# A change to a kernel

A Trainium2 kernel in Tile for eight cores. Each change is traced through the code before it is run; then its result is given, and at the end why.

## The inputs

From the reference program:

~~~python
kernel_name = 'mk_seq_preln_d1_jaxref_r4_86093f'
~~~

The reference program's inputs, by name, type and shape, before any split over the cores:

~~~text
L0_attn_hidden_states: bfloat16 [2, 2048, 256]
L0_attn_Wq: bfloat16 [256, 256]
L0_attn_bq: bfloat16 [256]
L0_attn_Wk: bfloat16 [256, 256]
L0_attn_bk: bfloat16 [256]
L0_attn_Wv: bfloat16 [256, 256]
L0_attn_bv: bfloat16 [256]
L0_attn_Ws: bfloat16 [256, 256]
L0_attn_bs: bfloat16 [256]
L0_ffn_Wg: bfloat16 [256, 8]
L0_ffn_bg: bfloat16 [8]
L0_ffn_W1: bfloat16 [8, 256, 1024]
L0_ffn_b1: bfloat16 [8, 1024]
L0_ffn_W2: bfloat16 [8, 1024, 256]
L0_ffn_b2: bfloat16 [8, 256]
~~~

## The kernel

This version passes the check below.

~~~python
import numpy as np
import concourse.bass as bass
from concourse import mybir
from concourse.masks import make_identity
from concourse.kernels.custom_comms.mesh import tile_mesh_allgather_device
BF = mybir.dt.bfloat16
F32 = mybir.dt.float32
I32 = mybir.dt.int32
AF = mybir.ActivationFunctionType
ALU = mybir.AluOpType
AX = mybir.AxisListType
ET = mybir.EngineType
EPS = 1e-5
LIMIT = 60.0
NE = 8
CAP = 64
def input_shard_spec():
    return {"L0_attn_hidden_states": (None, ("core_a", "core_b", "hbm"), None)}
def kernel(tc, ins, outs):
    nc = tc.nc
    x = ins["L0_attn_hidden_states"]
    out = outs[0]
    V, S, T, G, SY = nc.vector, nc.scalar, nc.tensor, nc.gpsimd, nc.sync
    from contextlib import ExitStack
    es = ExitStack()
    const = es.enter_context(tc.sbuf_pool(name="const", bufs=1))
    work = es.enter_context(tc.sbuf_pool(name="work", bufs=2))
    ppool = es.enter_context(tc.sbuf_pool(name="probs", bufs=4))
    psC = es.enter_context(tc.psum_pool(name="psC", bufs=1))
    psM = es.enter_context(tc.psum_pool(name="psM", bufs=1))
    psS = es.enter_context(tc.psum_pool(name="psS", bufs=3))
    wide, turn, rot = [True], [0], [2]
    def misc(shape, dt=F32):
        turn[0] = (turn[0] + 1) % rot[0]
        if wide[0] and turn[0]:
            return psS.tile(shape, dt, tag="sc", name="scm")
        return psM.tile(shape, dt, tag="m", name="m")
    def score_tile(shape=(128, 2, 512), dt=F32):
        return psS.tile(list(shape), dt, tag="sc", name="sc")
    es.enter_context(tc.manual_schedule(engines={ET.PE, ET.Activation, ET.SP}))
    def after(inst, other, cls=mybir.DependencyClass.NoSync):
        tc.add_manual_dep(
            inst.ins, other.ins.name,
            mybir.DependencyInfo(cls, mybir.DependencyReason.DATA),
            reason="keeps the first exchange ahead")
    wraw = {}
    raws = work.tile([128, 4, 2, 256], BF, tag="h", name="raws", bufs=2)
    xt = [const.tile([128, 2, 256], BF, name=f"xt{b}") for b in range(2)]
    def load_x(b):
        SY.dma_start(out=xt[b][:], in_=x[b].rearrange("(p j) d -> p j d", j=2))
    def load_w(n, eng):
        t = raws[:, len(wraw)]
        eng.dma_start(out=t, in_=ins["L0_attn_" + n].rearrange("(a p) e -> p a e", p=128))
        wraw[n] = t
    load_x(0)
    load_w("Wk", S)
    ident = const.tile([128, 128], BF, name="ident")
    identf = const.tile([128, 128], F32, name="identf")
    make_identity(nc, ident[:])
    KA = const.tile([128, 4, 8, 256], BF, name="KA")
    VA = const.tile([128, 4, 8, 2, 8, 18], BF, name="VA")
    Kg = [KA[:, i] for i in range(4)]
    Vg = [VA[:, i].rearrange("p r j h d -> p r (j h d)") for i in range(4)]
    NK = const.tile([128, 8, 2], F32, name="NK")
    cm = tc.collective(replica_groups=[list(range(8))], shared_outs=Kg + Vg + [NK[:]], sems=9)
    cc = cm.__enter__()
    vraw = const.tile([8, 128], BF, name="vraw")
    V.memset(vraw[:], 0.0)
    for i, n in enumerate(("L0_attn_bq", "L0_attn_bs")):
        G.dma_start(out=vraw[2 * i : 2 * i + 2, :], in_=ins[n].rearrange("(a p) -> a p", p=128))
    load_w("Wv", SY)
    bv_bc = const.tile([128, 256], BF, name="bv_bc")
    SY.dma_start(out=bv_bc[:], in_=ins["L0_attn_bv"][:].partition_broadcast(128))
    load_w("Wq", S)
    load_w("Ws", SY)
    load_x(1)
    hm = np.zeros((128, 20), np.float32)
    for p in range(128):
        hm[p, (p // 16) % 4] = 1.0
    hm[:, 4:12] = np.arange(8)
    for p in range(128):
        hm[p, 12 + p // 16] = 1.0
    hmask = const.tile([128, 20], F32, name="hmask")
    SY.dma_start(out=hmask[:], in_=nc.inline_tensor(hm, name="hm")[:])
    vl = [const.tile([128, 2, 2, 8, 18], BF, name=f"vl{b}") for b in range(2)]
    kl = [const.tile([128, 2, 256], BF, name=f"kl{b}") for b in range(2)]
    for b in range(2):
        V.memset(vl[b][:, :, :, :, 16:18], 1.0)
    hb = const.tile([128, 8], BF, name="hb")
    V.tensor_copy(hb[:], hmask[:, 12:20])
    w1 = const.tile([128, NE, 2, 1024], BF, name="w1")
    w2 = const.tile([128, NE, 8, 256], BF, name="w2")
    vecs = const.tile([128, 128], BF, name="vecs")
    bg_bc = const.tile([128, NE], BF, name="bg_bc")
    wg_bf = const.tile([128, 2, NE], BF, name="wg_bf")
    b2 = const.tile([NE, 256], BF, name="b2")
    pc = np.zeros((128, CAP + 128), np.float32)
    pc[:, :CAP] = np.arange(CAP) + 1
    pc[:, CAP:] = (np.arange(128)[:, None] < np.arange(128)[None, :])
    pcon = const.tile([128, CAP + 128], F32, name="pcon")
    tri = const.tile([128, 128], BF, name="tri")
    one = const.tile([128, 1], BF, name="one")
    V.memset(one[:], 1.0)
    iota = pcon[:, 0:CAP]
    wg = const.tile([128, 2, NE], F32, name="wg")
    def late_loads():
        SY.dma_start(out=vecs[0:64, :], in_=ins["L0_ffn_b1"].rearrange("e (c p) -> (e c) p", p=128))
        SY.dma_start(out=bg_bc[:], in_=ins["L0_ffn_bg"][:].partition_broadcast(128))
        SY.dma_start(out=wg_bf[:], in_=ins["L0_ffn_Wg"].rearrange("(a p) e -> p a e", p=128))
        SY.dma_start(out=b2[:], in_=ins["L0_ffn_b2"][:, :])
        after(G.tensor_copy(wg[:], wg_bf[:]), built[0])
        SY.dma_start(out=pcon[:], in_=nc.inline_tensor(pc, name="pc")[:])
        after(G.tensor_copy(tri[:], pcon[:, CAP:]), built[0])
    def weight_loads(behind):
        for e in range(NE):
            i = SY.dma_start(out=w1[:, e], in_=ins["L0_ffn_W1"][e].rearrange("(a p) f -> p a f", p=128))
            if e == 0:
                after(i, behind, mybir.DependencyClass.Sync)
        for e in range(NE):
            SY.dma_start(out=w2[:, e], in_=ins["L0_ffn_W2"][e].rearrange("(c p) d -> p c d", p=128))
    warm = const.tile([128, 1], F32, name="warm")
    epst = const.tile([128, 1], F32, name="epst")
    V.memset(warm[:], 1.0)
    V.memset(epst[:], EPS)
    S.activation(warm[:], warm[:], AF.Sqrt)
    mhalf = const.tile([128, 1], F32, name="mhalf")
    V.memset(mhalf[:], -0.5)
    def rstd_of(var, tag):
        ve = work.tile([128, 1], F32, tag=tag + "ve", name="ve")
        G.tensor_tensor(ve[:], var, epst[:], ALU.add)
        y = work.tile([128, 1], F32, tag=tag + "y", name="y")
        G.tensor_tensor(y[:], ve[:], mhalf[:], ALU.pow)
        return y
    xnT = [const.tile([128, 2, 256], BF, name=f"xnT{b}") for b in range(2)]
    lns = {}
    def ln_stats(b, j):
        if j == 0:
            lns[b] = work.tile([128, 2, 6], F32, tag="st", name="st")
        V.bn_stats(lns[b][:, j, :], xt[b][:, j, :])
    def ln(b):
        st = lns[b]
        mv = work.tile([128, 2, 2], F32, tag="mv", name="mv")
        for j in range(2):
            V.bn_aggr(mv[:, j, :], st[:, j, :])
        sd = work.tile([128, 2], F32, tag="sd", name="sd")
        rs = work.tile([128, 2], F32, tag="rs", name="rs")
        if b == 0:
            S.activation(sd[:], mv[:, :, 1], AF.Sqrt, bias=epst[:])
            V.reciprocal(rs[:], sd[:])
        else:
            G.tensor_tensor(sd[:], mv[:, :, 1], epst[:].to_broadcast([128, 2]), ALU.add)
            G.tensor_tensor(rs[:], sd[:], mhalf[:].to_broadcast([128, 2]), ALU.pow)
        return mv, rs
    def ln_apply(b, mv, rs):
        xn = work.tile([128, 2, 256], BF, tag="xn", name="xn")
        for j in range(2):
            V.tensor_scalar(xn[:, j, :], xt[b][:, j, :], mv[:, j, 0:1], rs[:, j : j + 1], ALU.subtract, ALU.mult)
        return xn
    def prep_tr(b, xn):
        ps = misc([128, 2, 256], BF)
        for j in range(2):
            for eb in range(2):
                T.transpose(ps[:, eb, j * 128 : (j + 1) * 128], xn[:, j, eb * 128 : (eb + 1) * 128], ident[:])
        (S.copy if b else V.tensor_copy)(xnT[b][:], ps[:])
    def prep_k(b, rts=(0, 1)):
        for rt in rts:
            ps = misc([128, 256])
            for eb in range(2):
                T.matmul(ps[:], wT["Wk"][:, eb, rt * 128 : (rt + 1) * 128], xnT[b][:, eb, :], start=eb == 0, stop=eb == 1)
            V.tensor_copy(kl[b][:, rt, :], ps[:])
    vps = {}
    def prep_v(b):
        ps = misc([128, 2, 256])
        for j in range(2):
            for eb in range(2):
                T.matmul(ps[:, j, :], xnT[b][:, eb, j * 128 : (j + 1) * 128], wT["Wv"][:, eb, :], start=eb == 0, stop=eb == 1)
        vps[b] = ps
    def prep_v_add(b, rt):
        ps = vps[b]
        V.tensor_tensor(vl[b][:, rt, :, :, 0:16], ps[:, :, rt * 128 : (rt + 1) * 128].rearrange("p j (h d) -> p j h d", d=16),
                        bv_bc[:, rt * 128 : (rt + 1) * 128].rearrange("p (h d) -> p h d", d=16).unsqueeze(1).to_broadcast([128, 2, 8, 16]), ALU.add)
    def exchange(i, dst, src):
        inc = cc.remote_dma_broadcast_einops(dst, src, remote_sem=cc.sems[i], repeat="R p f -> S p R f")
        cc.wait_inc(cc.sems[i], inc, acquire=[dst])
    def send_k(b, r):
        exchange(4 * b + r, Kg[2 * b + r], kl[b][:, r, :])
    def send_v(b, r):
        exchange(4 * b + 2 + r, Vg[2 * b + r], vl[b][:, r].rearrange("p j h d -> p (j h d)"))
    qx = {}
    thq = work.tile([128, 4, 2, 128], BF, tag="h", name="thq", bufs=2)
    def proj(n, c):
        ps = misc([128, 2, 128])
        for rt in range(2):
            for eb in range(2):
                T.matmul(ps[:, rt, :], wT[n][:, eb, rt * 128 : (rt + 1) * 128], xnT[c // 2][:, eb, (c % 2) * 128 : (c % 2 + 1) * 128], start=eb == 0, stop=eb == 1)
        return ps
    def prep_s(c):
        ps = proj("Ws", c)
        for rt in range(2):
            S.activation(thq[:, c, rt, :], ps[:, rt, :], AF.Tanh, bias=hbs[:, rt : rt + 1], scale=0.5)
    def prep_q(c):
        ps = proj("Wq", c)
        q1 = work.tile([128, 2, 128], BF, tag="q1", name="q1", bufs=1)
        s1 = work.tile([128, 2, 128], BF, tag="s1", name="s1", bufs=1)
        cs_ = slice(c * 128, (c + 1) * 128)
        for rt in range(2):
            V.tensor_scalar(q1[:, rt, :], ps[:, rt, :], bq[:, rt : rt + 1], None, ALU.add)
        V.tensor_scalar(s1[:], thq[:, c], 0.05, 1.0, ALU.mult, ALU.add)
        V.tensor_tensor(qs[:, :, cs_], q1[:], s1[:], ALU.mult)
    def build_qx(c):
        t = work.tile([128, 2, 4, 128], BF, tag="qx", name="qx", bufs=2)
        for j in range(4):
            last = V.tensor_scalar(t[:, :, j, :], qs[:, :, c * 128 : (c + 1) * 128], hmask[:, j : j + 1], None, ALU.mult)
        qx[c] = t
        return last
    built = []
    qs = const.tile([128, 2, 512], BF, name="qs")
    slow = const.tile([128, 64, 16], BF, name="slow")
    use = const.tile([128, 1], mybir.dt.uint16, name="use")
    V.memset(use[:], 0)
    V.memset(slow[:], 0.0)
    nk = const.tile([128, 2], F32, name="nk")
    got = []
    def guard_norms():
        sq = work.tile([128, 2, 2, 512], BF, tag="h", name="sq", bufs=2)
        ksq, qsq = [sq[:, 0, :, 256 * b : 256 * b + 256] for b in range(2)], sq[:, 1]
        for b in range(2):
            V.tensor_tensor(ksq[b], kl[b][:], kl[b][:], ALU.mult)
        V.tensor_tensor(qsq, qs[:], qs[:], ALU.mult)
        ps = misc([128, 2, 8, 8])
        for rt in range(2):
            for j in range(4):
                T.matmul(ps[:, 0, 4 * rt + j, :], ksq[j // 2][:, rt, (j % 2) * 128 : (j % 2 + 1) * 128], hb[:], start=True, stop=True)
                T.matmul(ps[:, 1, 4 * rt + j, :], qsq[:, rt, j * 128 : (j + 1) * 128], hb[:], start=True, stop=True)
        V.tensor_reduce(nk[:], ps[:].rearrange("p k a h -> p k (a h)"), AX.X, ALU.max)
        inc = cc.remote_dma_broadcast_einops(NK[:], nk[:], remote_sem=cc.sems[8], repeat="R p f -> S p R f")
        cc.wait_inc(cc.sems[8], inc, acquire=[NK[:]])
        cm.__exit__(None, None, None)
    flag = const.tile([1, 1], I32, name="flag")
    def guard_flag():
        g2 = work.tile([128, 2], F32, tag="g2", name="g2")
        got.append(V.tensor_reduce(g2[:], NK[:].rearrange("p r k -> p k r"), AX.X, ALU.max))
        ps = misc([1, 2, 128])
        for k in range(2):
            T.transpose(ps[:, k, :], g2[:, k : k + 1], identf[:])
        m = work.tile([1, 2], F32, tag="gm", name="gm")
        V.tensor_reduce(m[:], ps[:], AX.X, ALU.max)
        V.tensor_scalar(flag[:], m[:, 0:1], m[:, 1:2], (4.0 * LIMIT) ** 2, ALU.mult, ALU.is_le)
    def load_weights():
        load_wgb()
        weight_loads(got[0])
    def slow_rows(qf, scr, g, h, cj):
        p, pT = scr[:, 0].rearrange("p a f -> p (a f)"), scr[:, 1]
        at_ = bass.ds(g * 16 + cj * 8 + h, 1)
        q = qf[:, at_, :].rearrange("p a s -> p (a s)")
        mx = work.tile([128, 4], F32, tag="mx", name="mx", bufs=1)
        def scores(i):
            ps = misc([128, 512])
            T.matmul(ps[:], q, KA[:, bass.ds(g, 1), 2 * i : 2 * i + 2, :].rearrange("p a r f -> p (a r f)"), start=True, stop=True)
            return ps
        for i in range(4):
            V.tensor_reduce(mx[:, i : i + 1], scores(i)[:], AX.X, ALU.max)
        m1 = work.tile([128, 1], F32, tag="m1", name="m1", bufs=1)
        V.tensor_reduce(m1[:], mx[:], AX.X, ALU.max)
        nm = work.tile([128, 1], F32, tag="nm", name="nm", bufs=1)
        V.tensor_scalar(nm[:], m1[:], -0.25, None, ALU.mult)
        for i in range(4):
            S.activation(p[:, i * 512 : (i + 1) * 512], scores(i)[:], AF.Exp, bias=nm[:], scale=0.25)
        for a in range(2):
            pt = misc([128, 8, 128], BF)
            for i in range(8):
                T.transpose(pt[:, i, :], p[:, (8 * a + i) * 128 : (8 * a + i + 1) * 128], ident[:])
            V.tensor_copy(pT[:, 8 * a : 8 * a + 8, :], pt[:])
        ac = misc([128, 17])
        for i in range(16):
            v = VA[:, bass.ds(g, 1), i // 2, i % 2, bass.ds(h, 1), 0:17]
            T.matmul(ac[:], pT[:, i, :], v.rearrange("p a b d -> p (a b d)"), start=i == 0, stop=i == 15)
        rc = work.tile([128, 1], F32, tag="src", name="src", bufs=1)
        V.reciprocal(rc[:], ac[:, 16:17])
        V.tensor_scalar(slow[:, at_, :].rearrange("p a d -> p (a d)"), ac[:, 0:16], rc[:], None, ALU.mult)
    def guard():
        fast = nc.values_load(flag[0:1, 0:1], min_val=0, max_val=1)
        with tc.If(fast == 0):
            V.memset(use[:], 1)
            qf = work.tile([128, 64, 128], BF, tag="h", name="qf", bufs=2)
            scr = work.tile([128, 2, 16, 128], BF, tag="h", name="scr", bufs=2)
            qv = qf[:].rearrange("p (b r c h) s -> p r h b c s", b=2, r=2, c=2)
            for h in range(8):
                for rt in range(2):
                    V.tensor_scalar(qv[:, rt, h], qs[:, rt, :].rearrange("p (b c s) -> p b c s", b=2, c=2), hmask[:, 12 + h : 13 + h], None, ALU.mult)
            with tc.For_i(0, 4) as g:
                with tc.For_i(0, 8) as h:
                    with tc.For_i(0, 2) as cj:
                        slow_rows(qf, scr, g, h, cj)
    slots = [(c, g, j, rt) for c in range(4) for rt in range(2) for g in range(8) for j in range(2)]
    sc_tiles, p_tiles, accs = {}, {}, {}
    def emit_scores(k):
        c, g, j, rt = slots[k]
        ps = score_tile()
        for rg in range(2):
            sl = slice(64 * rg, 64 * rg + 64)
            T.matmul(ps[:, rg, :], KA[sl, 2 * (c // 2) + rt, g, j * 128 : (j + 1) * 128], qx[c][sl, rt, :, :], start=True, stop=True)
        sc_tiles[k] = ps
    def emit_exp(k):
        p = ppool.tile([128, 2, 512], BF, tag="p", name="p")
        S.activation(p[:], sc_tiles.pop(k)[:], AF.Exp, scale=0.25)
        p_tiles[k] = p
    def emit_ctx(k):
        c, g, j, rt = slots[k]
        if k % 32 == 0:
            accs[c] = psC.tile([128, 16, 17], F32, tag="acc", name="acc")
        p = p_tiles.pop(k)
        for rg in range(2):
            for jj in range(4):
                h = rt * 8 + rg * 4 + jj
                T.matmul(
                    accs[c][:, h, :],
                    p[:, rg, jj * 128 : (jj + 1) * 128],
                    VA[:, 2 * (c // 2) + rt, g, j, h - 8 * rt, 0:17],
                    start=(k % 32 == 0 and rg == 0 and jj == 0),
                    stop=(k % 32 == 31 and rg == 1 and jj == 3),
                    skip_group_check=True,
                )
    x2, x2n, x2b, xf, hpre, lg = {}, {}, {}, {}, {}, {}
    xm = const.tile([128, 4, 2, 128], BF, name="xm")
    wt = const.tile([128, 4, NE], F32, name="wt")
    acc = const.tile([128, 4, 256], F32, name="acc")
    sums = {}
    def post_copy(c):
        sums[c] = work.tile([128, 16, 17], F32, tag="xg", name="cs", bufs=1)
        V.tensor_copy(sums[c][:], accs.pop(c)[:])
    def post_norm(c):
        cs = accs.pop(3) if c == 3 else sums.pop(c)
        rc = work.tile([128, 16], F32, tag="rc", name="rc")
        V.reciprocal(rc[:], cs[:, :, 16])
        t = work.tile([128, 16, 16], F32, tag="x2", name="x2")
        V.tensor_tensor(t[:], cs[:, :, 0:16], rc[:].unsqueeze(2).to_broadcast([128, 16, 16]), ALU.mult)
        tf = t[:].rearrange("p h d -> p (h d)")
        sv = slow[:].rearrange("p (b r c h) d -> p b c r (h d)", b=2, r=2, c=2)
        V.copy_predicated(tf.rearrange("p (r x) -> p r x", r=2), use[:].unsqueeze(2).to_broadcast([128, 2, 128]), sv[:, c // 2, c % 2])
        V.tensor_tensor(tf, tf, xt[c // 2][:, c % 2, :], ALU.add)
        x2[c] = tf
        st = work.tile([128, 6], F32, tag="st2", name="st2")
        V.bn_stats(st[:], tf)
        mv = work.tile([128, 1, 2], F32, tag="mv2", name="mv2")
        V.bn_aggr(mv[:, 0, :], st[:])
        rs = rstd_of(mv[:, 0, 1:2], "m")
        n = work.tile([128, 256], F32, tag="x2n", name="x2n", bufs=1)
        V.tensor_scalar(n[:], tf, mv[:, 0, 0:1], rs[:, 0:1], ALU.subtract, ALU.mult)
        x2n[c] = n
        nb = work.tile([128, 256], BF, tag="x2b", name="x2b", bufs=4)
        G.tensor_copy(nb[:], n[:])
        x2b[c] = nb
    def post_tr(c):
        ps = misc([128, 2, 128])
        for eb in range(2):
            T.transpose(ps[:, eb, :], x2n[c][:, eb * 128 : (eb + 1) * 128], identf[:])
        f = work.tile([128, 2, 128], F32, tag="xf", name="xf", bufs=1)
        V.tensor_copy(f[:], ps[:])
        xf[c] = f
    wgb = const.tile([128, NE, 256], BF, name="wgb")
    wgd = nc.dram_tensor("wg_by_expert", [NE, 256], BF)
    def load_wgb():
        ps = misc([NE, 256], BF)
        for eb in range(2):
            T.transpose(ps[:, eb * 128 : (eb + 1) * 128], wg_bf[:, eb, :], ident[:])
        t = work.tile([NE, 256], BF, tag="h", name="wgt", bufs=2)
        V.tensor_copy(t[:], ps[:])
        i = SY.dma_start(out=wgd[:, :], in_=t[:])
        j = SY.dma_start(out=wgb[:], in_=wgd[:, :].partition_broadcast(128))
        after(j, i, mybir.DependencyClass.Sync)
    def gate_mm(c):
        l = work.tile([128, NE], F32, tag="l", name="l")
        if c == 3:
            ps = misc([128, NE])
            for eb in range(2):
                T.matmul(ps[:], xf[c][:, eb, :], wg[:, eb, :], start=eb == 0, stop=eb == 1)
            V.tensor_tensor(l[:], ps[:], bg_bc[:], ALU.add)
        else:
            for e in range(NE):
                d = work.tile([128, 256], F32, tag="gd", name="gd", bufs=1)
                V.scalar_tensor_tensor(d[:], x2n[c][:], 1.0, wgb[:, e, :], ALU.mult, ALU.mult, accum_out=l[:, e : e + 1])
            V.tensor_tensor(l[:], l[:], bg_bc[:], ALU.add)
        m8 = work.tile([128, 8], F32, tag="m8", name="m8")
        V.max(m8[:], l[:])
        nmd = work.tile([128, 1], F32, tag="nmd", name="nmd")
        V.tensor_scalar(nmd[:], m8[:, 0:1], m8[:, 1:2], -0.5, ALU.add, ALU.mult)
        ix = work.tile([128, 8], mybir.dt.uint32, tag="ix", name="ix")
        V.max_index(ix[:], m8[:], l[:])
        fx = work.tile([128, 2], F32, tag="fx", name="fx")
        V.tensor_copy(fx[:], ix[:, 0:2])
        mk = work.tile([128, NE], F32, tag="mk", name="mk")
        V.tensor_scalar(mk[:], hmask[:, 4:12], fx[:, 0:1], None, ALU.is_equal)
        mb = work.tile([128, NE], BF, tag="mb", name="mb")
        V.scalar_tensor_tensor(mb[:], hmask[:, 4:12], fx[:, 1:2], mk[:], ALU.is_equal, ALU.max)
        lg[c] = (l, nmd, mb)
    def gate_act(c):
        l, nmd, mb = lg[c]
        mk = work.tile([128, NE], F32, tag="mkh", name="mkh")
        G.tensor_scalar(mk[:], mb[:], 0.5, None, ALU.mult)
        ex = work.tile([128, NE], F32, tag="ex", name="ex")
        S.activation(ex[:], l[:], AF.Tanh, bias=nmd[:])
        V.scalar_tensor_tensor(wt[:, c], ex[:], 1.0, mk[:], ALU.add, ALU.mult)
    wbs = {}
    def post_b2(c):
        ps = misc([NE, 128])
        T.transpose(ps[:], wt[:, c], identf[:])
        wb = work.tile([NE, 128], BF, tag="wb", name="wb")
        V.tensor_copy(wb[:], ps[:])
        wbs[c] = wb
    def post_b2b(c):
        ps2 = misc([128, 256])
        T.matmul(ps2[:], wbs[c][:], b2[:], start=True, stop=True)
        V.tensor_tensor(acc[:, c], ps2[:], x2[c], ALU.add)
    obs = {}
    ob01 = const.tile([128, 2, 256], BF, name="ob01")
    pk, xg, hs, ST, ys = {}, {}, {}, {}, {}
    cnt = const.tile([1, 3 * NE], F32, name="cnt")
    cmax = const.tile([1, 2], F32, name="cmax")
    fits = const.tile([1, 1], I32, name="fits")
    def pack_rank(c):
        l, nmd, mb = lg[c]
        pp = misc([128, 2, NE])
        ps, ps2 = pp[:, 0], pp[0:1, 1]
        T.matmul(ps, tri[:], mb[:], start=True, stop=True)
        T.matmul(ps2, one[:], mb[:], start=True, stop=True)
        pos = work.tile([128, NE], F32, tag="pos", name="pos")
        V.scalar_tensor_tensor(pos[:], ps, 1.0, mb[:], ALU.add, ALU.mult)
        if c < 3:
            pack_slots(c, pos)
            V.tensor_copy(cnt[:, c * NE : c * NE + NE], ps2)
        else:
            V.tensor_reduce(cmax[:, 1:2], ps2, AX.X, ALU.max)
            V.tensor_scalar(fits[:], cmax[:, 1:2], cmax[:, 0:1], CAP + 0.5, ALU.max, ALU.is_le)
        if c == 2:
            V.tensor_reduce(cmax[:, 0:1], cnt[:], AX.X, ALU.max)
        return pos
    def pack_slots(c, pos):
        P = work.tile([128, NE, CAP], BF, tag="P", name="P", bufs=1)
        V.tensor_tensor(P[:], iota.unsqueeze(1).to_broadcast([128, NE, CAP]), pos[:].unsqueeze(2).to_broadcast([128, NE, CAP]), ALU.is_equal)
        pk[c] = P
    def pack_gather(c, ebs=(0, 1)):
        if 0 in ebs:
            xg[c] = work.tile([128, 2, NE * CAP], BF, tag="xg", name="xg", bufs=1)
        t = xg[c]
        for eb in ebs:
            ps = misc([128, NE * CAP])
            T.matmul(ps[:], x2b[c][:, eb * 128 : (eb + 1) * 128], pk[c][:].rearrange("p e s -> p (e s)"), start=True, stop=True)
            (S.copy if c == 3 and eb else V.tensor_copy)(t[:, eb, :], ps[:])
    Pwb = KA[:, 1, 4:8, :].rearrange("p a f -> p (a f)").rearrange("p (e c s) -> p e c s", e=NE, c=2)
    STb = KA[:, 1, 0:4, :].rearrange("p a f -> p (a f)").rearrange("p (e t) -> p e t", e=NE)
    def pack_weigh(c):
        w = Pwb[:, :, c, :] if c < 2 else work.tile([128, NE, CAP], BF, tag="Pw", name="Pw", bufs=1)[:]
        G.tensor_tensor(w, pk[c][:], wt[:, c].unsqueeze(2).to_broadcast([128, NE, CAP]), ALU.mult)
        return w
    def pack_back(c):
        w = pack_weigh(c)
        ps = misc([128, 4, 128], BF)
        for i in range(4):
            T.transpose(ps[:, i, :], w[:, 2 * i : 2 * i + 2, :].rearrange("p e s -> p (e s)"), ident[:])
        t = work.tile([128, 4, 128], BF, tag="ST", name="ST", bufs=2)
        V.tensor_copy(t[:], ps[:])
        ST[c] = t
    def pack_back_both(h):
        ps = misc([128, 4, 128], BF)
        for i in range(4):
            T.transpose(ps[:, i, :], Pwb[:, 4 * h + i].rearrange("p c s -> p (c s)"), ident[:])
        V.tensor_copy(STb[:, 4 * h : 4 * h + 4, :], ps[:])
    xp, twos = [], []
    last_add = [None]
    def w1_pack(c, e):
        if e == 0:
            if c % 2 == 0:
                two = work.tile([128, NE, 8, 2, CAP], BF, tag="h", name="hs", bufs=2)
                twos.append(two)
                hs[c], hs[c + 1] = two[:, :, :, 0], two[:, :, :, 1]
        if c < 3:
            ps = score_tile((128, 8, CAP)) if e > 5 and c == 2 else misc([128, 8, CAP])
        else:
            if e % 2 == 0:
                xp.append(score_tile((128, 2, 8, CAP)))
            ps = xp[-1][:, e % 2]
        for f in range(8):
            for eb in range(2):
                T.matmul(ps[:, f, :], w1[:, e, eb, f * 128 : (f + 1) * 128], xg[c][:, eb, e * CAP : (e + 1) * CAP], start=eb == 0, stop=eb == 1)
        if c < 3:
            V.tensor_tensor(hs[c][:, e], ps[:], b1T[:, e * 8 : e * 8 + 8].unsqueeze(2).to_broadcast([128, 8, CAP]), ALU.add)
        elif e % 2:
            last_add[0] = V.tensor_tensor(hs[c][:, e - 1 : e + 1].rearrange("p e f s -> p (e f) s"), xp[-1][:].rearrange("p e f s -> p (e f) s"),
                            b1T[:, e * 8 - 8 : e * 8 + 8].unsqueeze(2).to_broadcast([128, 16, CAP]), ALU.add)
    def gelu_pack(c, q, n=4, fs=slice(0, 8)):
        v = hs[c][:, n * q : n * q + n, fs]
        S.activation(v, v, AF.Gelu)
    def w2_pack(c, i):
        ps = misc([128, 256])
        for f in range(8):
            for q in range(2):
                T.matmul(ps[64 * q : 64 * q + 64, :], hs[c][:, 2 * i + q, f, :], w2[:, 2 * i + q, f, :], start=f == 0, stop=f == 7)
        y = work.tile([128, 256], BF, tag="ys", name="ys", bufs=6)
        V.tensor_copy(y[:], ps[:])
        ys[c, i] = y
    def gelu_both(e):
        v = twos[0][:, e]
        S.activation(v, v, AF.Gelu)
    def w2_both(e, then=None):
        ps = misc([128, 256])
        for f in range(8):
            T.matmul(ps[:], twos[0][:, e, f].rearrange("p c s -> p (c s)"), w2[:, e, f, :], start=f == 0, stop=f == 7)
        if then is not None:
            then()
        V.tensor_copy(KA[:, 0, e, :], ps[:])
    def scatter_both():
        ps = score_tile()[:, :, 0:256]
        for e in range(NE):
            for c in range(2):
                sl = slice(64 * c, 64 * c + 64)
                T.matmul(ps[:, c, :], STb[sl, e, :], KA[sl, 0, e, :], start=e == 0, stop=e == NE - 1)
        V.tensor_tensor(ob01[:], ps, acc[:, 0:2], ALU.add)
    sps = {}
    def scatter_mm(c, i):
        if i == 0:
            sps[c] = misc([128, 256])
        T.matmul(sps[c][:], ST[c][:, i, :], ys[c, i][:], start=i == 0, stop=i == 3)
    def scatter(c, first=0):
        for i in range(first, 4):
            scatter_mm(c, i)
        ps = sps[c]
        obs[c] = ob01[:, c] if c < 2 else work.tile([128, 256], BF, tag="ob", name="ob", bufs=2)[:]
        V.tensor_tensor(obs[c], ps[:], acc[:, c], ALU.add)
    useD = const.tile([128, 1], mybir.dt.uint16, name="useD")
    obD = const.tile([128, 3, 256], BF, name="obD")
    V.memset(useD[:], 0)
    G.memset(obD[:], 0.0)
    def dense_rows(c, e, h):
        ce = bass.ds(c * NE + e, 1)
        for hf in range(2):
            ps = misc([128, 4, 128])
            for f in range(4):
                for eb in range(2):
                    fs = slice((4 * hf + f) * 128, (4 * hf + f + 1) * 128)
                    T.matmul(ps[:, f, :], w1[:, bass.ds(e, 1), eb, fs].rearrange("p a f -> p (a f)"),
                             xm[:, bass.ds(c, 1), eb, :].rearrange("p a f -> p (a f)"), start=eb == 0, stop=eb == 1)
            V.tensor_tensor(h[:, 4 * hf : 4 * hf + 4, :], ps[:], b1T[:, bass.ds(e * 8 + 4 * hf, 4)].unsqueeze(2).to_broadcast([128, 4, 128]), ALU.add)
        S.activation(h[:], h[:], AF.Gelu)
        ps = misc([128, 256])
        for f in range(8):
            T.matmul(ps[:], h[:, f, :], w2[:, bass.ds(e, 1), f, :].rearrange("p a f -> p (a f)"), start=f == 0, stop=f == 7)
        a = acc[:, bass.ds(c, 1), :].rearrange("p a f -> p (a f)")
        V.scalar_tensor_tensor(a, ps[:], wt[:].rearrange("p c e -> p (c e)")[:, ce], a, ALU.mult, ALU.add)
    def overflow():
        ok = nc.values_load(fits[0:1, 0:1], min_val=0, max_val=1)
        with tc.If(ok == 0):
            V.memset(useD[:], 1)
            h = ppool.tile([128, 8, 128], BF, tag="p", name="p")
            post_b2(3)
            post_b2b(3)
            for c in range(4):
                ps = misc([128, 2, 128], BF)
                for eb in range(2):
                    T.transpose(ps[:, eb, :], x2b[c][:, eb * 128 : (eb + 1) * 128], ident[:])
                V.tensor_copy(xm[:, c], ps[:])
            with tc.For_i(0, 4) as c:
                with tc.For_i(0, NE) as e:
                    dense_rows(c, e, h)
            V.tensor_copy(obD[:], acc[:, 0:3, :])
            V.tensor_copy(x2[3], acc[:, 3])
            V.memset(wt[:, 3], 0.0)
    every = const.tile([128, 8, 512], BF, name="every")
    late = []
    def send(c):
        if c < 2:
            dst, src = every[:], ob01[:].rearrange("p j d -> p (j d)")
            o = out[0].rearrange("(r p j) d -> p r (j d)", r=8, j=2)
        else:
            if not late:
                late.append(work.tile([128, 2, 8, 256], BF, tag="h", name="every23", bufs=2))
            dst, src = late[0][:, c - 2], obs[c]
            o = out[1].rearrange("(r p j) d -> j p r d", r=8, j=2)[c - 2]
        tile_mesh_allgather_device(tc, dst, src, "R p f -> S p R f", replica_groups=[list(range(8))])
        SY.dma_start(out=o, in_=dst)
    def settle01():
        V.copy_predicated(ob01[:].rearrange("p j d -> p (j d)"), useD[:].to_broadcast([128, 512]), obD[:, 0:2, :].rearrange("p j d -> p (j d)"))
        send(0)
    def settle2():
        after(V.copy_predicated(obs[2], useD[:].to_broadcast([128, 256]), obD[:, 2, :]), last_add[0])
        send(2)
    wT = {}
    def weight_T(n, eng):
        ps = score_tile((128, 2, 256), BF)
        for rb in range(2):
            for eb in range(2):
                T.transpose(ps[:, eb, rb * 128 : (rb + 1) * 128], wraw[n][:, rb, eb * 128 : (eb + 1) * 128], ident[:])
        t = const.tile([128, 2, 256], BF, name=n + "T")
        (S.copy if eng is S else V.tensor_copy)(t[:], ps[:])
        wT[n] = t
    hand = tc.manual_schedule(engines={ET.PE, ET.Activation, ET.SP, ET.DVE, ET.Pool})
    hand.__enter__()
    for j in range(2):
        ln_stats(0, j)
    xn0 = ln_apply(0, *ln(0))
    weight_T("Wk", S)
    S.activation(warm[:], warm[:], AF.Exp)
    ln_stats(1, 0)
    prep_tr(0, xn0)
    ps = misc([128, 8], BF)
    T.transpose(ps[:], vraw[:], ident[0:8, 0:8])
    vT = const.tile([128, 8], F32, name="vT")
    S.copy(vT[:], ps[:])
    weight_T("Wq", S)
    ln_stats(1, 1)
    ln1 = ln(1)
    prep_k(0, (0,))
    send_k(0, 0)
    bq = vT[:, 0:2]
    hbs = const.tile([128, 2], F32, name="hbs")
    V.tensor_scalar(hbs[:], vT[:, 2:4], 0.5, None, ALU.mult)
    weight_T("Ws", S)
    prep_k(0, (1,))
    weight_T("Wv", S)
    xn1 = ln_apply(1, *ln1)
    prep_s(0)
    prep_q(0)
    built.append(build_qx(0))
    prep_v(0)
    prep_v_add(0, 0)
    send_v(0, 0)
    prep_tr(1, xn1)
    for c in range(1, 4):
        prep_s(c)
    send_k(0, 1)
    prep_v_add(0, 1)
    send_v(0, 1)
    hand.__exit__(None, None, None)
    emit_scores(0)
    emit_scores(1)
    late_loads()
    after(G.tensor_copy(identf[:], ident[:]), built[0])
    b1T = const.tile([128, 64], F32, name="b1T")
    def load_b1():
        ps = misc([128, 64], BF)
        T.transpose(ps[:], vecs[0:64, :], ident[0:64, 0:64])
        V.tensor_copy(b1T[:], ps[:])
    bg = {}
    def at(k, f, *a):
        bg.setdefault(k, []).append((f, a))
    at(3, prep_k, 1, (0,))
    at(3, send_k, 1, 0)
    at(5, prep_k, 1, (1,))
    at(5, send_k, 1, 1)
    at(7, prep_v, 1)
    for r in range(2):
        at(7, prep_v_add, 1, r)
        at(7, send_v, 1, r)
    for c in range(1, 4):
        at(7 + 2 * c, prep_q, c)
        at(c * 32 - 6, build_qx, c)
    at(26, load_b1)
    at(17, guard_norms)
    at(22, guard_flag)
    at(22, load_weights)
    at(28, guard)
    for c in range(3):
        k0 = (c + 1) * 32
        at(k0 + 1, post_norm, c)
        at(k0 + 1, gate_mm, c)
        at(k0 + 11, pack_rank, c)
        at(k0 + 12, gate_act, c)
        at(k0 + 13, pack_gather, c, (0,))
        at(k0 + 15, pack_gather, c, (1,))
        w1_at = [k0 + 17 + 2 * e for e in range(NE)]
        if c < 2:
            at(k0 + 34, pack_weigh, c)
            if c:
                at(k0 + 35, pack_back_both, 0)
                at(k0 + 41, pack_back_both, 1)
            at(k0 + 37, post_b2, c)
            at(k0 + 39, post_b2b, c)
        else:
            at(k0 + 16, post_b2, c)
            at(k0 + 21, pack_back, c)
            at(k0 + 27, post_b2b, c)
            w1_at = [k0 + i for i in (17, 19, 23, 25, 29, 31)]
        for e, k in enumerate(w1_at):
            at(k, w1_pack, c, e)
    zero = const.tile([128, 256], BF, name="zero")
    V.memset(zero[:], 0.0)
    def keep_clock(c):
        for i in range(2):
            T.matmul(accs[c][:, 0:16, 0:16], zero[:, 0:128], zero[:], start=False, stop=False, skip_group_check=True)
    def fill_clock(n):
        ps = score_tile((128, 256))
        for i in range(n):
            T.matmul(ps[:], zero[:, 0:128], zero[:], start=i == 0, stop=i == n - 1)
    for c in range(4):
        for k in range(c * 32 + 4, c * 32 + 16, 2):
            if c:
                at(k, keep_clock, c)
    wide[0] = False
    for b in range(64):
        k = 2 * b
        emit_exp(k)
        if b < 63:
            emit_scores(k + 2)
            emit_scores(k + 3)
        emit_exp(k + 1)
        edge = k % 32 == 0
        if b:
            if edge:
                emit_ctx(k - 1)
                post_copy(k // 32 - 1)
        for f, a in bg.get(k, []):
            f(*a)
        if b and not edge:
            emit_ctx(k - 1)
        emit_ctx(k)
        for f, a in bg.get(k + 1, []):
            f(*a)
    emit_ctx(127)
    wide[0] = True
    rot[0] = 4
    post_norm(3)
    for e in range(NE):
        gelu_both(e)
    w1_pack(2, 6)
    w1_pack(2, 7)
    fill_clock(4)
    for e in range(4):
        w2_both(e)
    post_tr(3)
    w2_both(4)
    gate_mm(3)
    gate_act(3)
    for i in range(4):
        gelu_pack(2, i, 2)
    w2_both(5)
    w2_both(6)
    pos3 = pack_rank(3)
    w2_both(7, overflow)
    pack_slots(3, pos3)
    w2_pack(2, 0)
    pack_gather(3)
    scatter_both()
    settle01()
    for e in range(NE):
        w1_pack(3, e)
        if e % 2:
            gelu_pack(3, e // 2, 2)
    w2_pack(2, 1)
    post_b2(3)
    w2_pack(2, 2)
    post_b2b(3)
    w2_pack(2, 3)
    pack_back(3)
    scatter(2)
    settle2()
    for i in range(3):
        w2_pack(3, i)
    scatter_mm(3, 0)
    scatter_mm(3, 1)
    w2_pack(3, 3)
    scatter(3, 2)
    send(3)
    es.close()
~~~

## The check

Each version is built for the chip and then run in the instruction-level simulator with its race detector on. The run must end, and the outputs must be finite and agree with the reference within bounds. A version can fail by a data race, a semaphore race, a deadlock, NaN or inf, wrong values, a read of memory that it has not written, or a refusal by the build. The simulator fills memory that was never written with NaN and refuses most reads of bytes that still belong to an earlier tile. Tile gives a tile its slot at its first write; tiles of one tag take their slots in the order in which the code first writes them, while other ready work may be reordered; a deadlock over slots is found when the kernel is built.

## Change 1, to the kernel above

~~~diff
--- before.py
+++ after.py
@@ -503,7 +503,7 @@
         v = twos[0][:, e]
         S.activation(v, v, AF.Gelu)
     def w2_both(e, then=None):
-        ps = misc([128, 256])
+        ps = misc([128, 256]) if then is None else score_tile((128, 256))
         for f in range(8):
             T.matmul(ps[:], twos[0][:, e, f].rearrange("p c s -> p (c s)"), w2[:, e, f, :], start=f == 0, stop=f == 7)
         if then is not None:
@@ -549,6 +549,7 @@
         V.scalar_tensor_tensor(a, ps[:], wt[:].rearrange("p c e -> p (c e)")[:, ce], a, ALU.mult, ALU.add)
     def overflow():
         ok = nc.values_load(fits[0:1, 0:1], min_val=0, max_val=1)
+        wide[0] = False
         with tc.If(ok == 0):
             V.memset(useD[:], 1)
             h = ppool.tile([128, 8, 128], BF, tag="p", name="p")
@@ -565,6 +566,7 @@
             V.tensor_copy(obD[:], acc[:, 0:3, :])
             V.tensor_copy(x2[3], acc[:, 3])
             V.memset(wt[:, 3], 0.0)
+        wide[0] = True
     every = const.tile([128, 8, 512], BF, name="every")
     late = []
     def send(c):
@@ -734,9 +736,10 @@
         gelu_pack(2, i, 2)
     w2_both(5)
     w2_both(6)
-    pos3 = pack_rank(3)
-    w2_both(7, overflow)
-    pack_slots(3, pos3)
+    with tc.manual_schedule(engines={ET.PE, ET.Activation, ET.SP, ET.DVE}):
+        pos3 = pack_rank(3)
+        w2_both(7, overflow)
+        pack_slots(3, pos3)
     w2_pack(2, 0)
     pack_gather(3)
     scatter_both()
~~~

### Trace

1. The hunks in order.
 - `w2_both`: its `ps` becomes `score_tile((128, 256))`, pool psS tag "sc", when `then` is given (e = 7 only); otherwise it stays `misc`.
 - `overflow`, entry: `wide[0] = False` before the `tc.If`, so every `misc` traced inside takes psM tag "m".
 - `overflow`, end: `wide[0] = True`.
 - Tail: `pack_rank(3)`, `w2_both(7, overflow)` and `pack_slots(3, pos3)` go under a nested `manual_schedule` that adds ET.DVE.

2. Space and shape. `score_tile` passes `list(shape)` and F32, giving 128 x 256 fp32 = 1 KiB per partition. The sc slot is sized by (2, 512) fp32 = 4 KiB, two banks. psS holds 3 x 2 = 6 banks, psM 1, and psC 1 (16 x 17 x 4 = 1088 bytes), 8 in all. The maximum does not grow. One matmul writes 256 fp32 columns, inside the first bank of the slot, within the Trainium skill's PSUM limit of one 2 KiB bank. `V.tensor_copy(KA[:, 0, e, :], ps[:])` still reads 256 columns, and VectorE may read PSUM.

3. Can the one psM buffer deadlock inside the If? `ps` of e = 7 is live across `then()`, since its reader comes afterwards. It now sits in psS, while `misc` inside tests `if wide[0] and turn[0]`, finds wide false, and returns psM. So the held slot and the requested slots are in different pools.
 The m tiles inside, in order: `post_b2(3)` transpose, read by the `wb` copy; `post_b2b(3)`, read by the add into acc; four transposes, each read by the copy into `xm[:, c]`; then in `dense_rows` hf = 0, hf = 1 and the w2 product, each read by its VectorE instruction before the next first write. No two are needed at once, so a single buffer suffices. On the first loop trip (c=0, e=0) and the last (c=3, e=7) the body is the same trace.

4. Who holds psM when the If begins? The latest m tile comes from an earlier `misc` such as those of `w2_both(4..6)`, `gate_mm(3)` or `pack_rank(3)`. Each has its readers earlier in the code, and none reads a value made in the If. The slot therefore frees.

5. Is wide correct outside? It was set to `True` after the main loop, `overflow` is called only once, and the restore follows the If in Python trace order. Both assignments run at build time whichever branch the chip takes.

6. The rotation shifts: `w2_both(7)` no longer advances `turn[0]`, so later misc calls land one place earlier in the cycle of four. Can a later pair collide on psM? The tile that stays open is `sps[3]`, from `scatter_mm(3, 0)`, across `w2_pack(3, 3)`. If `sps[3]` falls on turn 0 (psM), the next call has turn 1 and goes to psS; if `sps[3]` is in psS, two more slots are there. `sps[2]` is filled and read inside `scatter(2)` with no misc between. In `w1_pack(3, e)` the pair in `xp` is a score tile and is read at each odd e before the next. None collides under any offset.

7. DVE order in the new region: `pos`, then the reduce to `cmax[:, 1:2]`, `fits`, the If body, the copy into `KA[:, 0, 7]`, and the P compare. Does any wait on a later DVE instruction? `pos` needs `ps` from tri/mb, and mb comes from `gate_mm(3)`, earlier. `fits` needs `cmax[:, 0:1]`, written in `pack_rank(2)`. The copy needs PE's eight matmuls, issued before the If. P has bufs=1; its previous tile pk[2] is read by `pack_gather(2)` and `pack_back(2)`, both in the main loop. Every edge points backwards.

8. PE order is unchanged: rank matmuls, e = 7 matmuls, If, `w2_pack(2, 0)`, `pack_gather(3)`. The e = 7 tile needs an sc slot; the earlier sc tiles have their last uses ahead of it, `pp` included, whose readers head the DVE list. Nothing there waits for the If.

9. Is the nested region itself accepted? `hand` already nests a region with DVE within the outer one, and earlier unlisted DVE memsets precede it. An If inside a DVE-ordered region has no printed counterpart; the builder's handling is not shown, and no printed line refuses it.

10. Data hazards: the If's writes to `wt[:, 3]`, `x2[3]`, `acc`, `obD` keep their dependencies with later `post_b2(3)` and `settle01`. The e = 7 banks and the psM bank are disjoint, so PE writes in the If do not meet the pending copy. `pos3` is written before `pack_slots` reads it.

11. Weighing: no fault found. The riskiest access is the e = 7 product held across the If, closed by `score_tile` against psM-only `misc`. The remaining doubt is the If under DVE ordering. The forecast is a pass.

Verdict before the run: it passes the check (chance of passing: 83 in 100).

### Result

The version passed the check.

## Why change 1 passed

A near version deadlocked:

~~~text
concourse.bass_interp.DeadlockException: Deadlock detected!
Tile scm_3178 (needed by I-3171, BassTileConditionalBlock from kernel.py::552) is waiting for a slot of tag 'sc' of pool 'psS' (bufs=3); only 1 of that tag's slots is held (by scm_3148), but this control-flow block can't start until as many are free as its body uses.
If the tiles on a line above must be live at the same time, raise bufs= for their tag or give some of them another tag.
Core 0, ins I-3255, InstTensorCopy from kernel.py::511 deadlocked waiting for instruction I-3171, BassTileConditionalBlock from kernel.py::552 to start in instruction I-3255
[cut]
~~~

From that version to this one:

~~~diff
--- before.py
+++ after.py
@@ -504,5 +504,5 @@
         S.activation(v, v, AF.Gelu)
     def w2_both(e, then=None):
-        ps = misc([128, 256])
+        ps = misc([128, 256]) if then is None else score_tile((128, 256))
         for f in range(8):
             T.matmul(ps[:], twos[0][:, e, f].rearrange("p c s -> p (c s)"), w2[:, e, f, :], start=f == 0, stop=f == 7)
@@ -550,4 +550,5 @@
     def overflow():
         ok = nc.values_load(fits[0:1, 0:1], min_val=0, max_val=1)
+        wide[0] = False
         with tc.If(ok == 0):
             V.memset(useD[:], 1)
@@ -566,4 +567,5 @@
             V.tensor_copy(x2[3], acc[:, 3])
             V.memset(wt[:, 3], 0.0)
+        wide[0] = True
     every = const.tile([128, 8, 512], BF, name="every")
     late = []
~~~

With ET.DVE in the manual schedule, VectorE follows the written order, so `V.tensor_copy(KA[:, 0, e, :], ps[:])` for e = 7 must follow the `tc.If`, and its product stays live while the block waits to start. The block must therefore need no slot that only this copy frees.

The near version's message gives the rule: the block cannot start until as many slots of a tag are free as its body uses. It waited for tag 'sc' with one of three held, so the body needed all three. The holder scm_3148 is the e = 7 product: counted from the hunk headers, kernel.py::511 is `V.tensor_copy(KA[:, 0, e, :], ps[:])` and kernel.py::552 is the `tc.If`, and of the copies of `w2_both` only that of e = 7 is written behind the block. Its copy I-3255 waited for I-3171, and I-3171 waited for the copy's slot.

`wide[0] = False` before the `tc.If` breaks this. Every `misc` inside then returns `psM.tile`, so the body asks for no sc slot and for psM's single m slot, whose earlier readers all precede the block. `score_tile((128, 256))` fixes the held product in psS, so it can never hold that m slot. `wide[0] = True` restores the later rotation.

The name scm_3148 shows that `misc` had already given psS there. The entry line is thus the decisive one; that line without the `score_tile` edit is not run. In the kernel before the change DVE was not hand-ordered at this place, so the copy could be scheduled before the block.

On a chip. No chip run of this version is shown, and a pass in the simulator leaves that open.

The trace in hindsight. The forecast was right. Step 3 decided it: the held product and the body's tiles lie in different pools. Step 4 supplied the other half, that psM's slot is freed by readers ahead of the block.



Step 3 argued from reuse inside the body and did not state the start rule. That rule, from the message, asks for the body's slots before the block begins; one m slot meets it. Step 9 rested on builder handling that is not printed. The pass settles that doubt: an If inside a DVE-ordered region is accepted. A recount of step 6 agrees: only `w2_pack(3, 3)` calls `misc` while `sps[3]` is open.

To carry over. When an engine is put under manual order around a `tc.If`, check each tile that is written before the block and read after it on that engine. Count the slots of its tag that the whole body needs for tiles first written in it, since the block starts only when that many are free.
